# Opening phase of the fast path: PSUM bank placement of the first query/key groups, and the split and interleaving of the last V products

A Trainium2 kernel in Tile, reviewed for correctness before it was run.

## The reference

~~~python
import numpy as np
import jax
import jax.numpy as jnp
def _softmax(x, axis=-1):
    return jax.nn.softmax(x, axis=axis)
def _gelu(x):
    return jax.nn.gelu(x, approximate=True)
def _silu(x):
    return jax.nn.silu(x)
def _sigmoid(x):
    return jax.nn.sigmoid(x)
def _layernorm(x, axis=-1, eps=1e-5):
    m = jnp.mean(x, axis=axis, keepdims=True)
    v = jnp.var(x, axis=axis, keepdims=True)
    return (x - m) / jnp.sqrt(v + eps)
def _scatter_add(tgt, idx, src, axis=0):
    return tgt.at[idx].add(src)
def _segment_sum(src, seg, n):
    return jax.ops.segment_sum(src, seg, n)
kernel_name = 'mk_conv_seq_d1_conv_nchw512_10f044'
def setup_inputs(seed: int = 0):
    np.random.seed(seed)
    _w = jnp.asarray
    def _rec_inputs():
        import jax
        import jax.numpy as jnp
        _gk = jax.random.key(seed)
        x = 7.22e-05 + 1 * jax.random.normal(jax.random.fold_in(_gk, 1), (16, 512, 32, 32), jnp.float32)
        return x
    x = _rec_inputs()
    def _L0_conv_setup():
        import jax, jax.numpy as jnp
        import numpy as np
        NUM_HEADS = 4
        NUM_GROUPS = 8
        EPS = 1e-05
        key = jax.random.key(seed)
        ks = jax.random.split(key, 4)
        b, c, h, w = (16, 512, 32, 32)
        x = jax.random.normal(ks[0], (b, c, h, w), dtype=jnp.float32)
        norm_gamma = jnp.ones((c,), dtype=jnp.float32)
        norm_beta = jnp.zeros((c,), dtype=jnp.float32)
        qkv_w = jax.random.normal(ks[1], (3 * c, c), dtype=jnp.float32) * c ** (-0.5)
        qkv_b = jnp.zeros((3 * c,), dtype=jnp.float32)
        proj_w = jax.random.normal(ks[2], (c, c), dtype=jnp.float32) * c ** (-0.5)
        proj_b = jnp.zeros((c,), dtype=jnp.float32)
        return {'x': x, 'norm_gamma': norm_gamma, 'norm_beta': norm_beta, 'qkv_w': qkv_w, 'qkv_b': qkv_b, 'proj_w': proj_w, 'proj_b': proj_b}
    _L0_conv_all = _L0_conv_setup()
    _L0_conv_in = {k: v for k, v in _L0_conv_all.items() if k in ('norm_gamma', 'norm_beta', 'qkv_w', 'qkv_b', 'proj_w', 'proj_b', )}
    del _L0_conv_all
    return {
        "x": x,
        "L0_conv_norm_gamma": _L0_conv_in["norm_gamma"],
        "L0_conv_norm_beta": _L0_conv_in["norm_beta"],
        "L0_conv_qkv_w": _L0_conv_in["qkv_w"],
        "L0_conv_qkv_b": _L0_conv_in["qkv_b"],
        "L0_conv_proj_w": _L0_conv_in["proj_w"],
        "L0_conv_proj_b": _L0_conv_in["proj_b"],
    }
def reference(x, L0_conv_norm_gamma, L0_conv_norm_beta, L0_conv_qkv_w, L0_conv_qkv_b, L0_conv_proj_w, L0_conv_proj_b):
    import jax
    import jax.numpy as jnp
    def _L0_conv_ref(x, norm_gamma, norm_beta, qkv_w, qkv_b, proj_w, proj_b):
        import jax, jax.numpy as jnp
        import numpy as np
        NUM_HEADS = 4
        NUM_GROUPS = 8
        EPS = 1e-05
        b, c, h, w = x.shape
        nh = NUM_HEADS
        dh = c // nh
        n = h * w
        xg = x.reshape(b, NUM_GROUPS, -1)
        mu = jnp.mean(xg, axis=-1, keepdims=True)
        var = jnp.var(xg, axis=-1, keepdims=True)
        xn = ((xg - mu) * jax.lax.rsqrt(var + EPS)).reshape(b, c, h, w)
        xn = xn * norm_gamma[:, None, None] + norm_beta[:, None, None]
        qkv = jnp.einsum('oc,bchw->bohw', qkv_w, xn) + qkv_b[:, None, None]
        q, k, v = jnp.split(qkv, 3, axis=1)
        def to_heads(t):
            return t.reshape(b, nh, dh, n).transpose(0, 1, 3, 2)
        q, k, v = (to_heads(q), to_heads(k), to_heads(v))
        scale = dh ** (-0.5)
        attn = jax.nn.softmax(jnp.einsum('bhnd,bhmd->bhnm', q, k) * scale, axis=-1)
        out = jnp.einsum('bhnm,bhmd->bhnd', attn, v)
        out = out.transpose(0, 1, 3, 2).reshape(b, c, h, w)
        out = jnp.einsum('oc,bchw->bohw', proj_w, out) + proj_b[:, None, None]
        return x + out
    def _gn(v, G=32, eps=1e-5):
        B_, C_, H_, W_ = v.shape
        g = v.reshape(B_, G, C_ // G, H_, W_)
        m = jnp.mean(g, axis=(2, 3, 4), keepdims=True)
        s = jnp.var(g, axis=(2, 3, 4), keepdims=True)
        return ((g - m) / jnp.sqrt(s + eps)).reshape(v.shape)
    def _ln_c(v, eps=1e-6):
        m = jnp.mean(v, axis=1, keepdims=True)
        s = jnp.var(v, axis=1, keepdims=True)
        return (v - m) / jnp.sqrt(s + eps)
    def _ln_t(v, eps=1e-5):
        m = jnp.mean(v, axis=-1, keepdims=True)
        s = jnp.var(v, axis=-1, keepdims=True)
        return (v - m) / jnp.sqrt(s + eps)
    def _to_tokens(v):
        B_, C_, H_, W_ = v.shape
        return v.reshape(B_, C_, H_ * W_).transpose(0, 2, 1)
    def _from_tokens(t, like):
        B_, C_, H_, W_ = like.shape
        return t.transpose(0, 2, 1).reshape(B_, C_, H_, W_)
    x = _L0_conv_ref(x, L0_conv_norm_gamma, L0_conv_norm_beta, L0_conv_qkv_w, L0_conv_qkv_b, L0_conv_proj_w, L0_conv_proj_b)
    return x
~~~

## The kernel before

This version passed the check below.

Parts that the change does not touch are left out, as marked.

~~~python
import math
from contextlib import ExitStack, nullcontext
import concourse.bass as bass
import concourse.tile as tile
from concourse import mybir
from concourse.bass import ds, ts
from concourse.masks import make_identity
from concourse._compat import with_exitstack
F32 = mybir.dt.float32
I32 = mybir.dt.int32
AF = mybir.ActivationFunctionType
ALU = mybir.AluOpType
AX = mybir.AxisListType
P = 128
HEADS = 4
GROUPS = 8
EPS = 1e-5
BLK = 32
HALF = 512
LIMIT = 1e20
URGENT = 40
class Norm:
    def __init__(self, nc, gn, ps, avg, neghalf, gamma, beta, ncc, n, tags=("acc", "acc")):
        self.tags = tags
        self.nc, self.gn, self.ps, self.avg, self.neghalf = nc, gn, ps, avg, neghalf
# ... lines 26 to 30 left out
    def chunk_steps(self, mv, x, c):
        nc = self.nc
        st = self.gn.tile([P, self.n // HALF, 6], F32, tag="st", name="st")
# ... lines 34 to 42 left out
    def group_steps(self, mv, first=0, sign=1.0):
        nc, gn, k = self.nc, self.gn, mv.shape[1]
        t = {}
        def tile_(n):
            t[n] = gn.tile([P, k], F32, tag=n, name=n)
            return t[n]
        def bank(n):
            tag = self.tags[n == "pv"]
            t[n] = self.ps.tile([P, HALF], F32, tag=tag, name=n)[:, :k]
# ... lines 52 to 69 left out
    def shift(self, mu, sc, first=0):
        nc, k = self.nc, mu.shape[1]
        t = self.gn.tile([P, k], F32, tag="t", name="t")
        self.pin(nc.vector.tensor_mul(t, mu, sc))
        sh = self.gn.tile([P, k], F32, tag="sh", name="sh")
# ... lines 75 to 96 left out
):
    nc = tc.nc
    B, C, N = x.shape
    NCC = C // P
    NH2 = N // HALF
    NB = N // P
    GC = C // GROUPS
    SCALE = 1.0 / math.sqrt(C // HEADS)
    assert C // HEADS == P and P % GC == 0 and GC % 32 == 0 and NCC == 4 and NH2 == 2
    dims = (B, C, N, NCC, NH2, NB, GC, SCALE)
    const = ctx.enter_context(tc.tile_pool(name="const", bufs=1))
    avg = const.tile([P, P], F32, name="avg")
    neghalf = const.tile([P, NCC], F32, name="neghalf")
    gamma_sb = const.tile([P, NCC], F32, name="gamma_sb")
    beta_sb = const.tile([P, NCC], F32, name="beta_sb")
    qkb_sb = const.tile([P, 2 * NCC], F32, name="qkb_sb")
    vb_sb = const.tile([P, NCC], F32, name="vb_sb")
    projb_sb = const.tile([P, NCC], F32, name="projb_sb")
    flag = const.tile([1, 1], I32, name="flag")
# ... lines 116 to 124 left out
FACTORS = {
# ... lines 126 to 128 left out
SLOTS = {
# ... lines 130 to 132 left out
PARTS = (4, 3)
KC = 2
Q = 256
OUTER = ((1, 5), (2, 6), (7, 4), (3,))
ORDER = (1, 2, 6, 5, 7, 4, 3)
THIRDS = ((7, 8), (5, 2), (3, 4), (0, 1), (11, 6), (13, 10), (9,), (14, 12))
# ... lines 139 to 141 left out
RAW_B = {7: (0, 2), 8: (1, 0), 10: (1, 1), 13: (0, 1)}
RAW_A = {3: (1, 0), 4: (2, 1), 5: (2, 0), 9: (0, 1)}
FORMS_B = {
# ... lines 145 to 151 left out
FORMS_A = (
# ... lines 153 to 157 left out
PLACES = (
# ... lines 159 to 161 left out
OVER = {6: 3, 14: 0}
BIASED = {0: "-q-v", 2: "v", 3: "v", 5: "k+v", 12: "k-v", 14: "q+v"}
BIASED_PROJ = {2: 0, 3: 0, 7: 1}
HOMES = "ABABABCABABABACB"
OLD = 2
EARLY = (0, 1, 2, 3, 4)
FORM_STEPS = (
# ... lines 169 to 171 left out
BUILD = (
# ... lines 173 to 177 left out
SECOND = (8, 9)
FOLLOWS = {
    5: (8,), 7: (9,), 8: (10,), 9: (11,), 10: (12,), 11: (13,), 12: (14, 15),
}
FIRST_UNITS = (
    1, 0, 1, 1, 1, 2, 1, 2, 2, 1, 1, 2, 3, 2, 3, 3, 2, 2, 3, 4, 3, 4, 4, 3, 3, 4, 4, 4, 4,
)
def fast_path(ctx, tc, x, sources, out, consts, flag, dims):
# ... lines 186 to 189 left out
    HC = C // 2
    PAIRS = HEADS // 2
    DRAM, PSUM = bass.MemoryType.DRAM, bass.MemoryType.PSUM
    one = ctx.enter_context(tc.tile_pool(name="one", bufs=1))
    wpool = ctx.enter_context(tc.tile_pool(name="w", bufs=2))
    xpool = ctx.enter_context(tc.tile_pool(name="x", bufs=1))
    tpool = ctx.enter_context(tc.tile_pool(name="t", bufs=1))
    rpool = ctx.enter_context(tc.tile_pool(name="r", bufs=1))
    qkpool = ctx.enter_context(tc.tile_pool(name="qk", bufs=PAIRS))
    vpool = ctx.enter_context(tc.tile_pool(name="v", bufs=3))
    opool = ctx.enter_context(tc.tile_pool(name="o", bufs=HEADS + 2))
    ppool = ctx.enter_context(tc.tile_pool(name="p", bufs=3))
    lpool = ctx.enter_context(tc.tile_pool(name="l", bufs=1))
    upool = ctx.enter_context(tc.tile_pool(name="u", bufs=2))
    ypool = ctx.enter_context(tc.tile_pool(name="y", bufs=2))
    gn = ctx.enter_context(tc.tile_pool(name="gn", bufs=2))
    dpool = ctx.enter_context(tc.tile_pool(name="rows", bufs=4, space=DRAM))
    kept = ctx.enter_context(tc.tile_pool(name="kept", bufs=1, space=DRAM))
    ps_s = ctx.enter_context(tc.tile_pool(name="ps_s", bufs=2, space=PSUM))
    ps_o = ctx.enter_context(tc.tile_pool(name="ps_o", bufs=1, space=PSUM))
    ps_a = ctx.enter_context(tc.tile_pool(name="ps_a", bufs=2, space=PSUM))
    opening_banks = ExitStack()
    banks = {"first": opening_banks.enter_context(
        tc.tile_pool(name="ps_y", bufs=2, space=PSUM)
    )}
    def other_banks():
        opening_banks.close()
        banks["own"] = ctx.enter_context(tc.tile_pool(name="ps_z", bufs=1, space=PSUM))
    spans = one.tile([BLK, B * HEADS], F32, name="spans")
    ones = one.tile([BLK, 1], F32, name="ones")
    table = one.tile([P, 2, BLK], F32, name="table")
    xs, xb, vs, qs, ks, os_, ob = {}, {}, {}, {}, {}, {}, {}
    mvs, scaled, xw, qw = {}, {}, {}, {}
    old = min(OLD, B)
    every_x = xpool.tile([P, NCC * N], F32, tag="x", name="x")
    def load_x(b, chunks=range(NCC)):
        for c in chunks:
            if b not in xw:
                xw[b] = every_x
            xs[b, c] = xw[b][:, ts(c, N)]
# ... lines 230 to 235 left out
    home = {
        h: tpool.tile([P, 4, HALF], F32, tag=f"home{h}", name=f"home_{h}") for h in "AB"
    }
    load_x(0)
    primer = one.tile([BLK, 1], F32, name="primer")
# ... lines 241 to 246 left out
    eps = one.tile([P, 1], F32, name="eps")
    nc.vector.memset(eps, EPS)
    nc.gpsimd.memset(table, 0.0)
    for t, src in ((gamma_sb, gamma), (beta_sb, beta)):
        nc.gpsimd.dma_start(t, src)
    norm = Norm(nc, gn, ps_o, avg, neghalf, gamma_sb, beta_sb, NCC, N, ("o0", "o1"))
    def stats_steps(b, c):
        mean, spread_ = table[:, 0, c : c + 1], table[:, 1, c : c + 1]
        t = {}
        def first():
            if b == 1 and c < KC:
                if c == 0:
                    beside["junk"] = opool.tile([P, N], F32, tag="o", name="junk_1")
                t["junk"] = beside["junk"]
            else:
                t["junk"] = lpool.tile(
# ... lines 263 to 265 left out
            sums = t["sums"] = gn.tile([P, 3], F32, tag="st", name=f"sums_{b}_{c}")
# ... lines 267 to 277 left out
    def stats_group(b):
# ... lines 279 to 282 left out
        def gather():
            t["all"] = lpool.tile([P, N], F32, tag="tt", name=f"groups_{b}")
# ... lines 285 to 294 left out
        def scale():
            back = t["all"][:, 8 * BLK : 10 * BLK].rearrange("p (s j) -> p s j", s=2)
            v.transpose(back, t["both"].unsqueeze(2).to_broadcast([P, 2, BLK]))
            sc = gn.tile([P, NCC], F32, tag="sc", name="sc")
# ... lines 299 to 311 left out
    def own_t4(name="ot4"):
        t = tpool.tile([P, KC, HALF], F32, tag="ot4", name=name)
        return t
    def halves(tiles, prefix):
# ... lines 316 to 320 left out
        for n in ("t2", "t3", "t4"):
            if prefix == "x":
                t = tpool.tile([P, KC, HALF], F32, tag="f", bufs=3, name=f"x{n}")
# ... lines 324 to 365 left out
    for site in (*range(PAIRS), "proj", "v"):
        for g, group in enumerate(OUTER):
            for t, m in enumerate(PARTS):
                store[site, g, t] = kept.tile(
                    [P, len(group), m, P], F32, name=f"kept_{site}_{g}_{t}"
                )
    def stage_blocks(site):
# ... lines 373 to 375 left out
        for i in range(3):
            t = opool.tile([P, N], F32, tag="o", name=f"st_{site}_{i}")
# ... lines 378 to 385 left out
    def group_weights(site, g, first):
# ... lines 387 to 389 left out
        w = [
            (lpool if own else wpool).tile(
# ... lines 392 to 431 left out
    def inner_of(t):
        return {
            f"a{c + 1}{k + 1}": t[:, :, k, c, :] for k in range(KC) for c in range(2)
        }
    def keep_factors(site, groups, t, sums, eng):
        a = inner_of(t)
        s1, s2, s4 = sums
# ... lines 439 to 453 left out
    def stage_v():
        beside["v"] = vpool.tile([P, 4, HALF], F32, tag="v", name="wv")
        for i, n in enumerate(("a11", "s1", "a12", "s2")):
            wv[n] = beside["v"][:, i].rearrange("p (k m) -> p k m", m=HC)
        two = [ypool.tile([P, KC, HALF], F32, tag="y", name=f"wv_{i}") for i in range(2)]
        for i, n in enumerate(("a21", "a22", "s4")):
            wv[n] = two[i // 2][:, i % 2].rearrange("p (k m) -> p k m", m=HC)
        beside["spare"] = two[1][:, 1]
        wv["s3"] = wv["a21"]
        base = 2 * C
        for n in ("a11", "a21", "a22", "a12"):
            r, kk = int(n[1]) - 1, int(n[2]) - 1
            for k in range(KC):
                nc.sync.dma_start(
                    wv[n][:, k, :], qkv_wT[ts(KC * kk + k, P), ds(base + r * HC, HC)]
                )
    def keep_kept(site, part, eng):
        if site == "v":
            t = rpool.tile([P, 4, HALF], F32, tag=f"r{part}", name=f"kv_tt_{part}")
            tt = t[:, :2].rearrange("p s (f d) -> p s f d", d=P)
            beside["s4"] = t[:, 2].rearrange("p (f d) -> p f d", d=P)
        else:
            tt = lpool.tile([P, 2, 4, P], F32, tag="tt", name=f"kproj_tt_{part}")
# ... lines 477 to 485 left out
        for i, (n, g, o) in enumerate((("s3", 2, 0), ("a22", 2, 1), ("s4", 3, 0))):
            one = slice(i, i + 1)
            keep_factors(
                site, ((g, (o,)),),
                wv[n].rearrange("p k (c d) -> p k c d", c=2).unsqueeze(1),
                (tt[:, 0, one], tt[:, 1, one], beside["s4"][:, one]), eng,
            )
    def stage_proj():
        for n, block in raw_blocks("proj").items():
            nc.sync.dma_start(wv[n], block.rearrange("(k p) m -> p k m", p=P))
    def sum_proj():
        nc.vector.tensor_add(wv["s1"], wv["a21"], wv["a22"])
        nc.vector.tensor_sub(wv["s2"], wv["s1"], wv["a11"])
        nc.vector.tensor_sub(wv["s4"], wv["a12"], wv["s2"])
        nc.vector.tensor_sub(wv["s3"], wv["a11"], wv["a21"])
    ahead, inner_kept, late = {}, {}, {}
    def run(units):
        for u in units:
            u()
    def strassen(
        name, mm, out_, width=HALF, upper_first=False, copy=None, seeded=False, seed=None
    ):
        t = {}
        def bank(which):
            if which == "x":
                pool, bufs = ps_a, 2
            elif seeded and "own" in banks:
                pool, bufs = banks["own"], 1
            else:
                pool, which, bufs = banks["first"], "y", 2
            return pool.tile([P, HALF], F32, tag=which, bufs=bufs, name=f"{name}_{which}")
        def kept_copy(n):
            t[n] = upool.tile(
                [P, HALF], F32, tag=n, bufs=1 if n == "u3" else 2, name=f"{name}_{n}"
            )
            with tc.high_priority(URGENT):
                (copy or nc.scalar.copy)(t[n][:, :width], t["x"][:, :width], *(
                    () if copy is None else (int(n == "u3"),)
                ))
        def p1():
            t["x"] = bank("x")
            mm(t["x"], 1, True)
            if seed is not None:
                with tc.high_priority(URGENT):
                    nc.scalar.copy(seed, t["x"])
                return
            if not seeded:
                kept_copy("p1")
                return
            t["z"] = bank("z")
            with tc.high_priority(URGENT):
                nc.scalar.copy(t["z"][:, :width], t["x"][:, :width])
        def p2():
            if seed is not None:
                mm(seed, 2, False)
                out_("c11", seed)
                return
            if seeded:
                mm(t["z"], 2, False)
                out_("c11", t["z"])
                return
            own = upper_first
            acc = ps_s.tile([P, HALF], F32, tag="s", name=f"{name}_z") if own else bank("z")
            mm(acc, 2, True)
            out_("c11", acc, t["p1"])
        def p6():
            mm(t["x"], 6, False)
            kept_copy("u2")
        def p5():
            t["y"] = bank("y")
            mm(t["y"], 5, True)
        def p7():
            mm(t["x"], 7, False)
            kept_copy("u3")
            out_("c22", t["y"], t["u3"])
        def p4():
            mm(t["x"], 4, False)
            out_("c21", t["x"])
        def p3():
            mm(t["y"], 3, False)
            out_("c12", t["y"], t["u2"])
        units = {1: p1, 2: p2, 3: p3, 4: p4, 5: p5, 6: p6, 7: p7}
        return [units[i] for i in ((1, 5, 2, 6, 7, 4, 3) if upper_first else ORDER)]
    results_of = {}
    shift = {"now": 0, "next": 0}
    def two_levels(name, site, b, blocks, finish, sums="make", homes="BBBB", prepare=None):
        R = results_of[name] = {}
        haves, pairs = [{} for _ in OUTER], {}
        opening = b == 0 and site == 0
        def placed():
            return tc.high_priority(URGENT) if opening else nullcontext()
        def part(g, i, row=None):
            t = R[g][:, i]
            return t if row is None else t[:, row, :]
        def sum_tile(g, m):
            k = int(m[1]) - 1
            if homes[g] == "C":
                if k % 2 == 0:
                    pairs[g] = ppool.tile([P, N], F32, tag="p", name=f"{name}_{g}_{m}")
                t = pairs[g][:, ts(k % 2, HALF)]
            elif homes[g] == "F":
                if k % 2 == 0:
                    pairs[g] = tpool.tile(
# ... lines 589 to 595 left out
        def inner_block(g, i, m):
            if m[0] == "t":
                return haves[g][m][:, i, :]
            outer = blocks()[FACTORS[OUTER[g][i]][1]]
            return outer[int(m[1]) - 1][:, ts(int(m[2]) - 1, Q)]
        def make_sum(g, m):
# ... lines 602 to 619 left out
            if sums == "keep":
                t = dpool.tile([P, n, Q], F32, tag=f"{m}_{g}", bufs=1, name=f"kept_{m}_{g}")
                inner_kept[b, g, m] = t
                nc.gpsimd.dma_start(t, to)
        def group_units(g):
# ... lines 625 to 637 left out
            def inner(i, m):
                return inner_block(g, i, m)
            def mm(acc, j, first):
                an, bn = FACTORS[j]
                t, slot = SLOTS[an]
# ... lines 643 to 649 left out
            def out_(which, a, c=None):
# ... lines 651 to 653 left out
                elif opening and g == len(OUTER) - 1:
                    t = opool.tile([P, N], F32, tag="o", name=f"{name}_r{g}")
                    R[g] = t.rearrange("p (i r m) -> p i r m", i=1, r=2)
                elif g == len(OUTER) - 1:
                    R[g] = R[0]
                else:
                    if g == 0:
                        turns = b < old and (b > 0 or site not in range(PAIRS))
                        turns = turns and (site != "proj" or b + 1 < old)
                        shift["now"] = shift["next"] if turns else 0
                        shift["next"] = (shift["next"] + turns) % 3
                    R[g] = rpool.tile(
# ... lines 666 to 669 left out
                def view(t):
                    return t[:, : n * Q].rearrange("p (i q) -> p i q", q=Q)
                first = opening and g == len(OUTER) - 1
                behind_c22 = first and which == "c11"
                with (
                    tc.high_priority(2 * URGENT if first else URGENT),
                    tc.issue_after(latest["outer"].ins) if behind_c22 else nullcontext(),
                ):
                    if c is None:
                        empty(dst, view(a), row)
                    else:
                        latest["outer"] = nc.vector.tensor_add(dst, view(a), view(c))
            def empty(dst, src, row):
# ... lines 683 to 685 left out
                )
                if not prepare or not any(f in BIASED_PROJ for f in group):
                    nc.scalar.copy(dst, src)
                    return
                for i, f in enumerate(group):
                    if f not in BIASED_PROJ:
                        nc.scalar.copy(dst[:, i, :], src[:, i, :])
                        continue
                    o = KC * BIASED_PROJ[f] + row
# ... lines 695 to 698 left out
            p1, p2, p6, p5, p7, p4, p3 = strassen(
                f"{name}_{g}", mm, out_, n * Q, copy=empty if prepare else None,
                seeded=True,
            )
            def unit(*steps):
                def one():
                    for f in steps:
                        f()
                    with placed():
                        n = 2 if opening and g == len(OUTER) - 1 else 1
                        for _ in range(min(len(pending), n)):
                            pending.pop(0)()
                return one
            def end():
                combine(g)
                if g == len(OUTER) - 1:
                    with placed():
                        run(pending)
                    pending.clear()
            return [
                unit(
                    weights, lambda: first_sums((1,)) if g == 0 and sums == "load" else None,
                    lambda: inner_sum("t1"), lambda: inner_sum("t2"), p1,
                ),
                unit(lambda: inner_sum("t3"), p2), unit(lambda: inner_sum("t4"), p6),
                unit(lambda: load("t2"), lambda: ready(g), p5),
                unit(
                    lambda: load("t1"), p7,
                    first_keys if opening and g == len(OUTER) - 1 else lambda: None,
                ),
                unit(lambda: load("t3"), p4), unit(lambda: load("t4"), p3, end),
            ]
        def first_sums(groups=(0,)):
            for g in groups:
                for m in ("t1", "t2") if (b, site) == (0, 1) else ("t1", "t2", "t3", "t4"):
                    if sums == "load":
                        nc.sync.dma_start(sum_tile(g, m), inner_kept[b, g, m])
                    else:
                        make_sum(g, m)
        results = {1: ("c11",), 2: ("c22", "c21"), 3: ("c12",)}
        def ready(g):
            for which in results.get(g, ()) if prepare else ():
# ... lines 741 to 812 left out
    def head_tiles(b, pair):
        if (b, pair) in qw:
            return
        qw[b, pair] = [
            qkpool.tile([P, KC, N], F32, tag=f"qk{of}", name=f"qk{of}_{b}_{pair}")
            for of in range(2)
        ]
        for of, st in enumerate((qs, ks)):
            for r in range(KC):
                st[b, KC * pair + r] = qw[b, pair][of][:, r, :]
    def qk_groups(b, pair):
        def finish(which, r, a, c):
            of, half = int(which[1]) - 1, int(which[2]) - 1
# ... lines 826 to 831 left out
        return two_levels(
            f"qk_{b}_{pair}", pair, b, lambda: xb[b], finish,
            "make" if pair or b == 0 else "keep",
            "ABBB" if pair else "ABAB" if b > 0 else "BCBC",
        )
    def v_units(b, jj):
        def mm(acc, i, first):
            wi, bn = wv[FACTORS[i][0]], FACTORS[i][1]
            for k in range(KC):
                for g in range(2):
                    ins = nc.tensor.matmul(
                        acc[:, ts(g, HC)], xb[b][bn][k][:, ts(2 * jj + g, P)], wi[:, k, :],
                        start=(first and g == 0 and k == 0), stop=(k == KC - 1),
                        skip_group_check=True,
                    )
                    if first and i != 2:
                        tc.keep_in_program_order(ins)
                    run(between.pop((jj, i, 2 * k + g), ()))
        def out_(which, a, c=None):
            pair, half = int(which[1]) - 1, int(which[2]) - 1
            if (b, pair) not in vs:
                vs[b, pair] = vpool.tile([P, 2, NB, P], F32, tag="v", name=f"v_{b}_{pair}")
            j = half * (NB // 2) + 2 * jj
            dst = vs[b, pair][:, :, j : j + 2, :].rearrange("p h j d -> p j h d")
            def view(t):
                return t.rearrange("p (j h d) -> p j h d", j=2, h=2)
            if c is None:
                nc.scalar.copy(dst, view(a))
            else:
                nc.vector.tensor_add(dst, view(a), view(c))
        return strassen(f"v_{b}_{jj}", mm, out_, upper_first=True, seed=seeds[jj])
    def v_groups(b):
        rows = {}
        def finish(which, h, a, c):
            pair, half = int(which[1]) - 1, int(which[2]) - 1
            if h == 0:
                rows["to"] = ypool.tile(
# ... lines 869 to 873 left out
            turn_v(b, pair, half, h, t, rows["to"][:, h], rows)
        return two_levels(f"v_{b}", "v", b, lambda: xb[b], finish, "load", "ABAB")
    def turn_v(b, pair, half, h, t, u, rows):
        n = P // BLK
# ... lines 878 to 881 left out
        if h == 0:
            rows[half] = dpool.tile(
# ... lines 884 to 888 left out
    def read_v(b, pair, half, rows):
        n = P // BLK
        if (b, pair) not in vs:
            vs[b, pair] = vpool.tile(
                [P, NH2, 2, P, NB // NH2], F32, tag="v", name=f"v_{b}_{pair}"
            )
        for q in range(n):
# ... lines 896 to 905 left out
    def thirds(b):
        first = b == old
        def raw(G):
            return (first and G not in EARLY) or (b == old + 1 and G in SECOND)
        R, forms, made, sums, wts = {}, {}, {}, {}, {}
        pending, waiting = [], []
# ... lines 912 to 937 left out
        def make_forms(G):
# ... lines 939 to 942 left out
            forms[G] = tpool.tile([P, KC, 2, W3], F32, tag="f", bufs=3, name=f"f_{b}_{G}")
# ... lines 944 to 957 left out
        def make_sum(G, m):
# ... lines 959 to 976 left out
            if m in ("t2", "t4"):
                i = 2 * (m == "t4")
                t = dpool.tile(
# ... lines 980 to 989 left out
        def load_weights(G, t):
            p, g = parts(G)
            m, n = PARTS[t], size(G)
            wts[G, t] = wpool.tile([P, 2, m, P], F32, tag=f"w{t}", name=f"w{t}_{b}_{G}")
# ... lines 994 to 1042 left out
        def group_units(G):
            p, g = parts(G)
            n = size(G)
            group = THIRDS[g]
            def mm(acc, j, start):
                an, bn = FACTORS[j]
                t, slot = SLOTS[an]
# ... lines 1050 to 1057 left out
            def out_(which, a, c=None):
# ... lines 1059 to 1064 left out
                if i not in R:
                    R[i] = rpool.tile([P, 3, 2, W3], F32, tag=f"r{i}", name=f"r3_{b}_{i}")
# ... lines 1067 to 1081 left out
            def before(k):
# ... lines 1083 to 1104 left out
                H = FOLLOWS.get(G)
# ... lines 1106 to 1109 left out
            def unit(k):
                def one():
# ... lines 1112 to 1117 left out
                    if waiting and late["heads"]:
                        run(waiting)
                        waiting.clear()
                    if G == 2 * count - 1 and k == len(us) - 1:
# ... lines 1122 to 1125 left out
        def turn_part(p, h, part):
            half, q = divmod(part, 2)
            if (p, half) not in turned:
                turned[p, half] = [
                    ypool.tile([P, KC, HALF], F32, tag="y", name=f"vu_{b}_{p}_{half}"), 0
# ... lines 1131 to 1140 left out
            rows = dpool.tile([2 * P, HALF], F32, tag="v", name=f"vd_{b}_{p}_{half}")
# ... lines 1142 to 1149 left out
        def combine(G):
# ... lines 1151 to 1160 left out
            def final(m, n, add, i, j, frees=()):
# ... lines 1162 to 1171 left out
                def v():
                    if "vt" not in made:
                        made["vt"] = vpool.tile([P, KC, N], F32, tag="v", name=f"vt_{b}")
# ... lines 1175 to 1231 left out
    home_c = tpool.tile([P, 6 * P], F32, tag="homeC", name="home_C")
    spare = home_c.rearrange("p (s k d) -> p s k d", s=3, k=KC)
    biases = {"v": vb_sb}
    for what in ("q+v", "-q-v", "k+v", "k-v"):
        biases[what] = one.tile([P, HEADS], F32, name=f"bias_{len(biases)}")
# ... lines 1237 to 1242 left out
    for p_ in range(PAIRS):
        for g_, group_ in enumerate(THIRDS):
            for t_, m_ in enumerate(PARTS):
                store3[p_, g_, t_] = kept.tile(
# ... lines 1247 to 1250 left out
    forms_kept = {
        (p_, c_): kept.tile([P, len(kept_a), KC, P], F32, name=f"kepta_{p_}_{c_}")
# ... lines 1253 to 1257 left out
    def take(where):
        if where == "v":
            t = vpool.tile([P, 8, KC, P], F32, tag="v", name="a_v")
# ... lines 1261 to 1263 left out
        while len(tiles) < 3:
            t = opool.tile([P, N], F32, tag="o", name=f"a_o{len(tiles)}")
# ... lines 1266 to 1268 left out
    def form_steps(p, c):
# ... lines 1270 to 1278 left out
        def slot(f):
# ... lines 1280 to 1282 left out
            return quads(OVER[f]) if f in OVER else spare[:, k - 8]
        def add(first, last):
            def of(what):
                return quads(2 * what[0] + what[1]) if isinstance(what, tuple) else made[what]
            for f, op, a, e in FORMS_A[first:last]:
# ... lines 1288 to 1291 left out
                )
        def send(first, last):
            t = builder["tiles"]
            for i, n, src in (
# ... lines 1296 to 1387 left out
    def proj_groups(b):
# ... lines 1389 to 1394 left out
        def prepare(which):
            own = which == "c12"
            t = ys[which] = own_t4(f"y_{b}_{which}") if own else ypool.tile(
# ... lines 1398 to 1401 left out
            tc.add_manual_dep(
# ... lines 1403 to 1431 left out
    def score(s, half):
        b, h, j = where(s)
        sc = ps_s.tile([P, HALF], F32, tag="s", name=f"s_{s}_{half}")
# ... lines 1435 to 1438 left out
        if half == 0:
            ps[s] = ppool.tile([P, N], F32, tag="p", name=f"p_{s}")
# ... lines 1441 to 1444 left out
    def running_sum(s, half):
# ... lines 1446 to 1450 left out
        if j == 1:
            if (b, h) not in tot:
                tot[b, h] = lpool.tile([P, N], F32, tag="tot", name=f"tot_{b}_{h}")
# ... lines 1454 to 1458 left out
    def denominators(b, h):
        t = tot.pop((b, h))
        tt = lpool.tile([P, N // BLK, BLK], F32, tag="tt", name=f"tt_{b}_{h}")
# ... lines 1462 to 1464 left out
        part = lpool.tile([P, N // BLK], F32, tag="part", name=f"part_{b}_{h}")
        nc.vector.tensor_reduce(part, tt, AX.X, ALU.add)
        l = lpool.tile([BLK, 4, BLK], F32, tag="l", name=f"l_{b}_{h}")
# ... lines 1468 to 1470 left out
        if b * HEADS + h == B * HEADS - 1:
            every = inverse[b, h] = gn.tile([P, BLK], F32, tag="every", name="every")
# ... lines 1473 to 1476 left out
        else:
            nc.vector.transpose(l[:, 3, :], l[:, 2, :])
            r = lpool.tile([BLK, BLK], F32, tag="r", bufs=2, name=f"r_{b}_{h}")
# ... lines 1480 to 1482 left out
        def span():
            worst = lpool.tile([BLK, BLK], F32, tag="worst", name=f"worst_{b}_{h}")
# ... lines 1485 to 1493 left out
    def spread_inverse(b, h, step):
        if step == 0:
            row = rows_of[b, h] = dpool.tile([1, N], F32, tag="row", name=f"row_{b}_{h}")
# ... lines 1497 to 1500 left out
        rinv[b, h] = lpool.tile([P, N], F32, tag="rinv", name=f"rinv_{b}_{h}")
        nc.scalar.dma_start(rinv[b, h], rows_of.pop((b, h)).to_broadcast((P, N)))
    def last_division(b, h):
        every = inverse.pop((b, h))
        inv = lpool.tile([P, N], F32, tag="rinv", name="rinv_last")
# ... lines 1506 to 1517 left out
    def weighted_sum(s, half):
        b, h, j = where(s)
        if j == 0:
            po[half] = ps_o.tile([P, HALF], F32, tag=f"o{half}", name=f"po_{b}_{h}_{half}")
# ... lines 1522 to 1526 left out
        if j == NB - 1:
            if (b, h) not in os_:
                os_[b, h] = opool.tile([P, N], F32, tag="o", name=f"o_{b}_{h}")
# ... lines 1530 to 1535 left out
    def bias_of_v(b, h):
        nc.scalar.activation(os_[b, h], os_[b, h], AF.Identity, bias=vb_sb[:, h : h + 1])
    def spread(plan, units, first, last):
        for i, u in enumerate(units):
            plan[first + i * (last - first) // len(units)].append(u)
    SIZES = {0: (0, 2, 2, 2, 1, 2, 2, 2, 1, 2, 2, 2, 2, 2, 2, 2),
# ... lines 1542 to 1545 left out
    halfway, flow, carry = [], [], []
    def products(plan, units, last, sizes=None):
        spread(plan, [None] * len(units), 0, last or NB)
        sizes = SIZES[sizes or last]
# ... lines 1550 to 1553 left out
    def staggered(lists, starts=None):
# ... lines 1555 to 1557 left out
        return [u for _, _, u in sorted(at, key=lambda t: t[:2])]
    def paced(groups, stride):
        halves_ = [[] for _ in range(stride * len(groups) + 1)]
        for g, us in enumerate(groups):
# ... lines 1562 to 1569 left out
    def last_loads(what):
# ... lines 1571 to 1581 left out
        wide = [
            qkpool.tile([P, KC, N], F32, tag=f"qk{g}", name=f"wl_{g}") for g in range(2)
# ... lines 1584 to 1615 left out
    def last_projection(b):
        y, bl = late["y"], ob[b]
        x_, w_, z_, kept_ = {}, {}, {}, {}
        def mm(acc, r, p, first, ks=range(KC), columns=slice(None)):
            for k in ks:
                latest["product"] = nc.tensor.matmul(
# ... lines 1622 to 1631 left out
        def copy(r, n):
            tag = "p1" if (n, r) == ("u3", 1) else n
            t = upool.tile(
# ... lines 1635 to 1647 left out
        for r in range(2):
            z_[r] = ps_s.tile([P, HALF], F32, tag="s", name=f"lz_{r}")
            mm(z_[r], r, 2, True, (0,))
        for r in range(2):
            w_[r] = ps_o.tile([P, HALF], F32, tag=f"o{r}", name=f"lw_{r}")
            mm(w_[r], r, 3, True, (0,))
        for r in range(2):
            x_[r] = ps_a.tile([P, HALF], F32, tag="x", name=f"lx_{r}")
# ... lines 1656 to 1675 left out
        all_ = gn.tile([1, 1], F32, tag="fine", name="fine")
# ... lines 1677 to 1693 left out
        v = banks["own"].tile([P, HALF], F32, tag="y", name="lv_0")
# ... lines 1695 to 1697 left out
        for i, (pool, tag) in enumerate(((banks["own"], "z"), (ps_s, "s"))):
            v = pool.tile([P, HALF], F32, tag=tag, name=f"lv_1{i}")[:, :Q]
# ... lines 1700 to 1710 left out
    def plan_head(b, h):
# ... lines 1712 to 1793 left out
        elif b + 1 == B:
# ... lines 1795 to 1802 left out
            else:
                os_[b, h] = opool.tile([P, N], F32, tag="o", name=f"o_{b}_{h}")
# ... lines 1805 to 1835 left out
        return plan
    def warm(n, jj):
        for _ in range(n):
            i = warmed[jj]
# ... lines 1840 to 1845 left out
    def open_image(units):
        pin = tc.keep_in_program_order
        mvs[0] = gn.tile([P, NCC, 2], F32, tag="mv", name="mv_0")
        mean, var = ([mvs[0][:, c, i : i + 1] for c in range(NCC)] for i in range(2))
        act, dve = nc.scalar, nc.vector
        def sum_(o, i, j, add=False, eng=dve):
            return pin((eng.tensor_add if add else eng.tensor_sub)(o, i, j))
        class Chain:
            def __init__(self, *chunks):
                self.c = chunks
                self.e = gn.tile(
                    [P, len(chunks), 2], F32, tag=f"e{chunks[0]}", name=f"e_{chunks[0]}"
                )
                banks_ = [
                    ps_o.tile([P, HALF], F32, tag=f"o{c % 2}", name=f"pm_{c}")
# ... lines 1861 to 1864 left out
            def small(self, n, k=None):
                k, n = k or len(self.c), f"{n}{self.c[0]}"
                return gn.tile([P, k], F32, tag=n, name=f"{n}_{self.c[0]}")
# ... lines 1868 to 1938 left out
        def stats_on_vector(c):
            st = gn.tile([P, NH2, 6], F32, tag="st", name=f"st_{c}")
# ... lines 1941 to 1948 left out
        def stats_on_scalar(c):
            junk = lpool.tile([P, N], F32, tag="tt", name="junk_0")
            off = gn.tile([P, 1], F32, tag="off", name="off")
# ... lines 1952 to 2010 left out
        square_c()
        xb[0] = halves([xs[0, c] for c in range(NCC)], "x")
        bl = xb[0]
        between[1, 1, 0] = [
            lambda: urgent(lower.pivot, 0, mean[KC]),
            lambda: first_of_all(lower.about_on_scalar, 0),
            lambda: pin(urgent(normalise, 0, 1, 1)),
        ]
        between[1, 1, 1] = [lambda: run(units[:1])]
        between[0, 1, 1] = [lambda: urgent(lower.pivot, 1, pivot)]
        run(units[1:2])
        sum_(bl["t1"][0], bl["b12"][0], bl["b11"][0])
        sum_(wv["s1"], wv["a21"], wv["a22"], True)
        run(steps[1:])
        urgent(lower.about, 1)
        sum_(bl["t1"][1], bl["b12"][1], bl["b11"][1])
        between[0, 5, 1] = [lambda: urgent(lower.product), lambda: run(units[3:4])]
        run(units[2:3])
        with tc.high_priority(URGENT):
            beside["pow"] = lower.power()
# ... lines 2031 to 2035 left out
        for half in range(NH2):
            for c in range(KC, NCC):
                pin(normalise(0, c, half, c % 2 == 1))
            if half == 0:
                sum_(wv["s2"], wv["s1"], wv["a11"])
        for k in range(KC):
            last = sum_(bl["t2"][k], bl["b22"][k], bl["t1"][k])
        with tc.issue_after(last.ins):
            for k in range(KC):
                nc.vector.tensor_sub(bl["t3"][k], bl["t2"][k], bl["b11"][k])
            nc.vector.tensor_sub(wv["s3"], wv["a11"], wv["a21"])
            for k in range(KC):
                nc.vector.tensor_sub(bl["t4"][k], bl["b21"][k], bl["t2"][k])
            nc.vector.tensor_sub(wv["s4"], wv["a12"], wv["s2"])
        return last
    stage_v()
    stage_blocks(0)
    seeds = [ps_s.tile([P, HALF], F32, tag="s", name=f"seed_{jj}") for jj in range(2)]
# ... lines 2054 to 2056 left out
    with tc.issue_after(opened.ins):
        run(units[4:-1])
        stage_sums(0)
        groups = [iter(units[-1:])] + [iter(us) for us in qk_groups(0, 0)]
        for i in FIRST_UNITS:
            next(groups[i])()
    next_v, next_qk = [], [qk_groups(0, 1)]
    with tc.issue_after(opened.ins):
        ahead["qk_0_1"]()
# ... lines 2066 to 2071 left out
    for s in range(steps + 1):
        units = []
        if s < steps:
# ... lines 2075 to 2081 left out
            if j == NB - 1 and h == 2 and b + 1 < old:
                next_v.append(v_groups(b + 1))
                next_qk.append(qk_groups(b + 1, 1))
                units.append(ahead[f"v_{b + 1}"])
        if NB < s < steps and s % NB == 1:
            denominators(*where(s - 2)[:2])
# ... lines 2088 to 2122 left out
def general_path(ctx, tc, x, sources, out, consts, dims):
# ... lines 2124 to 2127 left out
    pool = ctx.enter_context(tc.tile_pool(name="g_one", bufs=1))
    work = ctx.enter_context(tc.tile_pool(name="g_two", bufs=2))
    rows = ctx.enter_context(tc.tile_pool(name="g_rows", bufs=NB))
    ps_s = ctx.enter_context(tc.tile_pool(name="g_ps_s", bufs=1, space=bass.MemoryType.PSUM))
    ps_t = ctx.enter_context(tc.tile_pool(name="g_ps_t", bufs=2, space=bass.MemoryType.PSUM))
    ps_a = ctx.enter_context(tc.tile_pool(name="g_ps_a", bufs=2, space=bass.MemoryType.PSUM))
    ident = pool.tile([P, P], F32, name="ident")
    make_identity(nc, ident)
    wqkv = [pool.tile([P, 3 * C], F32, name=f"gw_{c}") for c in range(NCC)]
    wproj = [pool.tile([P, C], F32, name=f"gwp_{c}") for c in range(NCC)]
# ... lines 2138 to 2141 left out
    def product(lhs, rhs):
        acc = ps_a.tile([P, HALF], F32, tag="acc", name="g_acc")
# ... lines 2144 to 2146 left out
    with tc.For_i(0, B, 1) as b:
        xs = [pool.tile([P, N], F32, name=f"gx_{c}") for c in range(NCC)]
        xn = [pool.tile([P, N], F32, name=f"gxn_{c}") for c in range(NCC)]
        vs = [pool.tile([P, C], F32, name=f"gv_{j}") for j in range(NB)]
        q = [pool.tile([P, N], F32, name=f"gq_{w}") for w in range(2)]
        o = [pool.tile([P, N], F32, name=f"go_{h}") for h in range(HEADS)]
        mv = work.tile([P, NCC, 2], F32, tag="mv", name="g_mv")
# ... lines 2154 to 2163 left out
        for h in range(HEADS):
# ... lines 2165 to 2173 left out
            l = work.tile([P, NB], F32, tag="l", name="g_l")
            ps = []
            for pair in range(NB // 2):
                s = ps_s.tile([P, 2, N], F32, tag="s", name="g_s")
# ... lines 2178 to 2183 left out
                nmax = work.tile([P, 2], F32, tag="nmax", name="g_nmax")
                nc.vector.tensor_reduce(nmax, s, AX.X, ALU.max, negate=True)
                nc.scalar.mul(nmax, nmax, SCALE)
                for i in range(2):
                    p = rows.tile([P, N], F32, tag="p", name="g_p")
# ... lines 2189 to 2193 left out
            rinv = work.tile([P, NB], F32, tag="rinv", name="g_rinv")
            nc.vector.reciprocal(rinv, l)
            for qb, p in enumerate(ps):
                nc.scalar.activation(p, p, AF.Identity, scale=rinv[:, qb : qb + 1])
                pT = work.tile([P, NB, P], F32, tag="pT", name="g_pT")
                for g in range(NB // 4):
                    t = ps_t.tile([P, 4, P], F32, tag="t", name="g_t")
# ... lines 2201 to 2203 left out
                acc = ps_a.tile([P, HALF], F32, tag="acc", name="g_po")
# ... lines 2205 to 2212 left out
        for i in range(NCC):
            for half in range(NH2):
                acc = product(lambda c: wproj[c][:, ts(i, P)], lambda c: o[c][:, ts(half, HALF)])
                y = work.tile([P, HALF], F32, tag="y", name="g_y")
# ... lines 2217 to 2221 left out
def kernel(**inputs):
# ... lines 2223 to 2245 left out
    args = [
        nc.dram_tensor(f"in_{n}", v.shape, mybir.dt.from_np(v.dtype), kind="ExternalInput").ap()
        for n, v in arrays.items()
    ]
    args.append(nc.dram_tensor("out_y", (b, c, h * w), F32, kind="ExternalOutput").ap())
# ... lines 2251 to 2255 left out
~~~

## The change

The opening query/key groups now take their seeded bank from `ps_s` and their second accumulator from `ps_o`, instead of the two `ps_y` banks that the V products use. V therefore no longer has to finish first. Its product 3 for the second half is cut into four single matmuls that fill gaps between the query/key units through `FIRST_UNITS`. V's `u2` copies move to the idle `p1` tag, and `own_y` fixes the order of the tags in the pool that later replaces `ps_y`.

~~~diff
--- before.py
+++ after.py
@@ -179,9 +179,10 @@
 FOLLOWS = {
     5: (8,), 7: (9,), 8: (10,), 9: (11,), 10: (12,), 11: (13,), 12: (14, 15),
 }
 FIRST_UNITS = (
-    1, 0, 1, 1, 1, 2, 1, 2, 2, 1, 1, 2, 3, 2, 3, 3, 2, 2, 3, 4, 3, 4, 4, 3, 3, 4, 4, 4, 4,
+    1, 0, 1, 1, 1, 2, 1, 0, 2, 2, 1, 1, 2, 3, 2, 3, 3, 2, 2, 3, 4, 3, 4, 4, 0, 3, 3, 4, 4,
+    0, 4, 0, 4,
 )
 def fast_path(ctx, tc, x, sources, out, consts, flag, dims):
     nc = tc.nc
     B, C, N, NCC, NH2, NB, GC, SCALE = dims
@@ -214,8 +215,9 @@
     )}
     def other_banks():
         opening_banks.close()
         banks["own"] = ctx.enter_context(tc.tile_pool(name="ps_z", bufs=1, space=PSUM))
+        banks["own"].tile([P, HALF], F32, tag="y", bufs=1, name="own_y")
     spans = one.tile([BLK, B * HEADS], F32, name="spans")
     ones = one.tile([BLK, 1], F32, name="ones")
     table = one.tile([P, 2, BLK], F32, name="table")
     xs, xb, vs, qs, ks, os_, ob = {}, {}, {}, {}, {}, {}, {}
@@ -502,22 +504,27 @@
     def run(units):
         for u in units:
             u()
     def strassen(
-        name, mm, out_, width=HALF, upper_first=False, copy=None, seeded=False, seed=None
+        name, mm, out_, width=HALF, upper_first=False, copy=None, seeded=False, seed=None,
+        places=None, pieces=(),
     ):
         t = {}
         def bank(which):
             if which == "x":
                 pool, bufs = ps_a, 2
+            elif places is not None:
+                pool, which = places[which]
+                bufs = 2 if pool is ps_s else 1
             elif seeded and "own" in banks:
                 pool, bufs = banks["own"], 1
             else:
                 pool, which, bufs = banks["first"], "y", 2
             return pool.tile([P, HALF], F32, tag=which, bufs=bufs, name=f"{name}_{which}")
         def kept_copy(n):
+            tag = "p1" if seed is not None and n == "u2" else n
             t[n] = upool.tile(
-                [P, HALF], F32, tag=n, bufs=1 if n == "u3" else 2, name=f"{name}_{n}"
+                [P, HALF], F32, tag=tag, bufs=1 if n == "u3" else 2, name=f"{name}_{n}"
             )
             with tc.high_priority(URGENT):
                 (copy or nc.scalar.copy)(t[n][:, :width], t["x"][:, :width], *(
                     () if copy is None else (int(n == "u3"),)
@@ -564,8 +571,15 @@
         def p3():
             mm(t["y"], 3, False)
             out_("c12", t["y"], t["u2"])
         units = {1: p1, 2: p2, 3: p3, 4: p4, 5: p5, 6: p6, 7: p7}
+        if pieces:
+            def last():
+                pieces[-1](t["y"])
+                out_("c12", t["y"], t["u2"])
+            return [units[i] for i in (1, 5, 2, 6, 7, 4)] + [
+                lambda f=f: f(t["y"]) for f in pieces[:-1]
+            ] + [last]
         return [units[i] for i in ((1, 5, 2, 6, 7, 4, 3) if upper_first else ORDER)]
     results_of = {}
     shift = {"now": 0, "next": 0}
     def two_levels(name, site, b, blocks, finish, sums="make", homes="BBBB", prepare=None):
@@ -697,9 +711,11 @@
                         bias=projb_sb[:, o : o + 1],
                     )
             p1, p2, p6, p5, p7, p4, p3 = strassen(
                 f"{name}_{g}", mm, out_, n * Q, copy=empty if prepare else None,
-                seeded=True,
+                seeded=True, places={
+                    "z": (ps_s, "s"), "y": (ps_o, f"o{g % 2}"),
+                } if opening else None,
             )
             def unit(*steps):
                 def one():
                     for f in steps:
@@ -858,9 +874,20 @@
             if c is None:
                 nc.scalar.copy(dst, view(a))
             else:
                 nc.vector.tensor_add(dst, view(a), view(c))
-        return strassen(f"v_{b}_{jj}", mm, out_, upper_first=True, seed=seeds[jj])
+        def piece(acc, k, g):
+            nc.tensor.matmul(
+                acc[:, ts(g, HC)], xb[b][FACTORS[3][1]][k][:, ts(2 * jj + g, P)],
+                wv[FACTORS[3][0]][:, k, :], start=False, stop=(k == KC - 1),
+                skip_group_check=True,
+            )
+        return strassen(
+            f"v_{b}_{jj}", mm, out_, upper_first=True, seed=seeds[jj],
+            pieces=[
+                lambda acc, k=k, g=g: piece(acc, k, g) for k in range(KC) for g in range(2)
+            ] if jj else (),
+        )
     def v_groups(b):
         rows = {}
         def finish(which, h, a, c):
             pair, half = int(which[1]) - 1, int(which[2]) - 1
@@ -2054,11 +2081,11 @@
     warmed = [0, 0]
     units = staggered([v_units(0, 0), v_units(0, 1)], (0, 0))
     opened = open_image(units)
     with tc.issue_after(opened.ins):
-        run(units[4:-1])
+        run(units[4:-5])
         stage_sums(0)
-        groups = [iter(units[-1:])] + [iter(us) for us in qk_groups(0, 0)]
+        groups = [iter(units[-5:])] + [iter(us) for us in qk_groups(0, 0)]
         for i in FIRST_UNITS:
             next(groups[i])()
     next_v, next_qk = [], [qk_groups(0, 1)]
     with tc.issue_after(opened.ins):
~~~

## The check

The check is the build for the chip, then a run in the instruction-level simulator with its race detector on. The run must end, and the outputs must be finite and agree with the reference within bounds. The ways it can end:

A. it passes
B. a data race: two accesses to the same memory (SBUF, PSUM or DRAM) that nothing orders, a PSUM bank conflict among them
C. a semaphore race: a wait that different increments can meet, or an increment or clear that is not ordered with a wait and can change what the wait sees
D. deadlock or hang: instructions wait on each other for ever, whether the build finds the cycle, the simulator stops, or the run times out
E. NaN or inf turns up in an output or on the way
F. wrong values: finite, but they differ from the reference by more than the check allows
G. a read of memory that was never written or still holds another tile's data, or an access out of bounds
H. the build refuses the kernel: no space, an operand or instruction that the hardware rules do not allow, or a check of the builder such as low-precision accumulation
I. the chip stops the program with an error

## The review, before the run

**Unit counts.** `v_units(0, 0)` returns 7 units. `v_units(0, 1)` returns 6 + 3 + 1 = 10. If `staggered` sorts by (start + index, list), as its visible key suggests, `units[-5:]` is V0's product 3, three pieces and `last`. `FIRST_UNITS` holds five 0s and seven each of 1 to 4, 33 in all. No iterator runs out or is left over. With the zeros removed, the order is the old one, so `latest["outer"]` still names the same add for `behind_c22`.

**Slots over the new list (positions 0 to 32).**
- z in `ps_s` (2 slots): [0,2], [5,8], [13,15], [20,22]. The two `seeds` end with the c11 copies in `units[4:-5]`, earlier in the code. Safe.
- y in `ps_o` (1 slot per tag): `o0` is held over [4,11] and [19,26], `o1` over [12,18] and [27,32]. There is no overlap. The `pm_` statistics tiles come earlier and `po` comes later.
- x in `ps_a` (2 slots): [0,10], [5,17], [13,25], [20,30]. At most two are live. Both V x tiles end at p4, before the list.
- `u2` (2 slots): [3,11], [9,18], [16,26], [23,32]. At most two are live. V1's copy now lives until 31, which would have been a third, but it sits in `p1` with V0's. Safe.
- `ps_y`: only V0's and V1's y. V1's last use is at 31, before the last query/key unit at 32. The old code used this pool up to its last unit, so the hidden `other_banks()` call should come after the list.

**Written bits.** This is the numerical risk. A seeded group has ScalarE write z, then runs `mm(t["z"], 2, False)`. The Trainium skill's PSUM page says a matmul without the first flag adds only where the bit is set, and ScalarE does not set bits.
- In `ps_s`, V's product 2 has written both 256-column halves of each seed bank, so all 512 bits are set. The z groups never start there and so never clear them.
- Within this list, both `ps_y` banks are last written by V. One start clears the bank, and then all 512 columns are written. At the end of this list either bank would suit a z. The 256-wide starting product of the opening pair's group 3, which leaves half a bank's bits clear, now falls in `o1`; the following `po` should start its own group there.
- y in `ps_o` begins with `mm(t["y"], 5, True)`, so earlier bits do not matter.

**Pieces.** `piece` repeats the operands of `mm` for product 3, in the same k-outer, g-inner order, with `start=False` and the same stop. The lambdas bind `k`, `g` and `f` by default argument. The c22 read of `t["y"]` is traced in p7 before the first piece, and c12 is read in `last`. Any `between` entry for (1, 3, n) would be lost, but none is visible.

**Operands held longer.** If `FACTORS` follows the visible Strassen-Winograd sums, product 3 reads `wv["s4"]` and the `b22` view of `every_x`. `sum_proj` overwrites `wv["s4"]` and `load_x(1)` overwrites `every_x`. Position 31 must be traced before both. `qk_groups(0, 1)` still needs `xb[0]` after the list, so the image load must be later. `pending` looks like the outer combinations only, since each `two_levels` drains it at its end. Likely safe, though the staging calls are hidden.

**Engine order.** Tile makes the cross-engine waits for the new tiles. The reassigned banks add no dependence from an earlier unit on a later one, so no cycle appears.

**Space.** The PSUM tags total eight banks before and after the swap. In SBUF, `p1` now asks for `bufs=2`. `last_projection` already uses that tag, but its `bufs` is hidden. If it said 1, the tags would disagree or 2 KiB per partition would be added to a tight layout. The existing `kept_copy("p1")` asks for 2, which suggests agreement.

**Least trusted place.** `banks["own"].tile(..., name="own_y")` is never written or read. It takes no slot, because a slot comes at the first write. It should only register the tag, but a builder that dislikes a tile without accessors would stop here.

Chances: A 0.74, B 0.02, C 0.01, D 0.06, E 0.01, F 0.07, G 0.03, H 0.06, I 0.00.

Forecast: A

## The result

The version passed the check. It also gave the right result on a Trainium2 chip.

## Which parts matter

Each of these was run through the same check:

- the change without its part at lines 518 to 568 (from `t[n] = upool.tile(`) of the kernel before: passed the check
- the change without its part at lines 862 to 2060 (from `return strassen(f"v_{b}_{jj}", mm, out_, upper_first=True, seed=seeds[`) of the kernel before: was refused by the build ("StopIteration:  /   line 2268, in kernel: attention_block(tc, *args) /   line 119, in attention_block: fast_path(fast, tc, x, sources, out, consts, flag, dims)")

## Why

The version passed the check and gave the right result on a Trainium2 chip. The explanations below come from reading the code, except where a run is named.

**The schedule and the unit lists agree.** `v_units(0, 0)` returns 7 units and `v_units(0, 1)` returns 6 + 3 + 1 = 10. If `staggered` sorts as its visible key suggests, `groups = [iter(units[-5:])]` holds the first half's product 3, three pieces and `last`. `FIRST_UNITS` has five 0s and seven each of 1 to 4.

A run decides how tight this coupling is. With the part from `return strassen(f"v_{b}_{jj}"` to line 2060 left out, `groups[0]` again holds one unit. The second 0 then finds the iterator empty, and the build stopped with "StopIteration:".

**PSUM slots.** Counting positions from 0, the four `y` tiles live over [4,11], [12,18], [19,26] and [27,32]. `f"o{g % 2}"` alternates them over two one-slot tags, so no tag has two live tiles. The `z` tiles live over [0,2], [5,8], [13,15] and [20,22], which fits the two slots of `ps_s`. The framework orders each reuse after the earlier tile's accesses. A single shared `ps_o` tag would also not overlap in this order, so the alternation leaves slack (not run).

**Written bits.** A seeded group copies into `z` with ScalarE and then runs `mm(t["z"], 2, False)`. The Trainium skill's "PSUM — Partial Sum Buffer" says such a matmul adds only where the written bit is set, and that ScalarE does not set it. Product 2 of V has already written both 256-column halves of each seed bank, so every column's bit is set when `z` moves in. A bank last started by the 256-wide group 3 would have half its bits clear, and a wide `z` there would lose half its seed (not run). For the opening query/key groups, that start in `y` now falls in `o1`.

**Product 3 in pieces.** Each piece uses `start=False`, so it adds to product 5 in `t["y"]`. A start flag there would clear the bank's bits and lose sums. The lambdas bind `k=k, g=g`; without this, all four would compute the last block (not run).

**Copies of `u2`.** The second half's `u2` is now needed until position 31, so it sits in the `p1` tag. The run without lines 518 to 568 passed. That range starts at the tag change and ends where `if pieces:` is inserted, so it seems to drop both. V then has 14 units, and by the same sort the last five are products 7 and 4 of the second half interleaved with product 4 of the first, then both products 3. Both `u2` slots stay held to code positions 29 and 31, while the first query/key group wants one at position 3. The two `x` slots of `ps_a` are likewise held to positions 7 and 24, while that group wants one at position 0. The build still found an order, which fits V's last products being ready early and free to move ahead. If the range does drop both, the check passes without the tag move and the cutting together; no run drops either one alone.

**Not settled.** No run removes `own_y`, the new `places` or the new `FIRST_UNITS` alone. The need for `own_y`, and what the old placement would do with the new order, stay open. No run gives timings.

## On a chip

By the Trainium skill's "PSUM — Partial Sum Buffer", written bits persist from one kernel to the next on a core, within one process, so a nonzero seed should rest on bits that matmuls of the same kernel have set; by the code, V's product 2 does this for the `ps_s` banks. The chip run gave the right result, but nothing shown varies the state an earlier kernel left behind.

## The review in hindsight

The forecast was right. The deciding step was to count units against the schedule: "`FIRST_UNITS` holds five 0s and seven each of 1 to 4, 33 in all." The run that ended in `StopIteration` confirms that the list and the slice of `units` that feeds it must agree; the other run seems to drop the split but kept the list and the slice, and it passed. Writing out live ranges per tag then closed the slot questions, and asking which matmul last set each bank's bits closed the numerical one for the `ps_s` banks.

Two points were weaker. The review said that V1's `u2` copy "would have been a third" and marked the move to `p1` safe, which was right, but it did not ask what a third live copy would do. A copy without a slot waits until one is released, and that is a deadlock if the release depends on the waiter. The run without that part passed.

It also took "The existing `kept_copy("p1")` asks for 2" as a sign that the tag's `bufs` agree. In the quoted callers, V passes a seed and `two_levels` passes `seeded=True`, so neither reaches that call. The doubt about `bufs` was fair, but this evidence for closing it was thin. The worry over `own_y` was marked as the least trusted place, and the build accepted the tile.

## What to carry to other kernels

When a hand-written issue order names units by list index, recount both sides whenever a product is split: going back to the unsplit product and the one-unit slice, with the new list kept, stopped the build here with `StopIteration`. When a seeded accumulation moves to another PSUM bank, find the last start flag in that bank and check that matmuls of the same kernel have since written every column and every 32-partition quadrant the seed covers. When a buffer's lifetime grows past its slots, work out whether the release depends on the waiter; a variant that reads as having more live copies than slots still passed here.
